# A change to a kernel

A Trainium2 kernel in raw Bass. Each change is traced through the code before it is run; then its result is given, and at the end why.

## The inputs

From the reference program:

~~~python
kernel_name = 'mk_gnn_resnorm_d4_gnn_r8_887f20'
~~~

The reference program's inputs, by name, type and shape:

~~~text
x: float32 [1250, 1024]
src: int32 [21250]
dst: int32 [21250]
L0_gnn_qmask: float32 [50, 60, 2]
L0_gnn_W1: float32 [1024, 512]
L0_gnn_b1: float32 [512]
L0_gnn_gate_w: float32 [4, 1024, 1]
L0_gnn_gate_b: float32 [4, 1]
L1_gnn_W_self0: float32 [1024, 1024]
L1_gnn_W_neigh0: float32 [1024, 1024]
L1_gnn_b0: float32 [1024]
L1_gnn_W_self1: float32 [1024, 1024]
L1_gnn_W_neigh1: float32 [1024, 1024]
L1_gnn_b1: float32 [1024]
L2_gnn_W: float32 [1024, 1024]
L2_gnn_a: float32 [1, 2048]
L3_gnn_W: float32 [1024, 1024]
L3_gnn_b: float32 [1024]
~~~

## The kernel

This version passes the check below. Parts that the changes do not touch are left out, as marked.

~~~python
import numpy as np
import concourse.bass as bass
from concourse import mybir
from contextlib import ExitStack
from dataclasses import dataclass
from itertools import accumulate
N, D, E = 1250, 1024, 21250
T = 125
NT = N // T
NC = E // T
HW = 512
PER = E // N
MARGIN = 250
RING = 8
BATCH = 10
# ... lines 16 to 21 left out
WIN = [(max(0, (T * c - MARGIN) // PER), min(N - 1, (T * c + T - 1 + MARGIN) // PER)) for c in range(NC)]
SPAN = [[b for b in range(NB) if BLOCK[b][0] <= hi and lo < BLOCK[b][1]] for lo, hi in WIN]
C_FIRST = [min(c for c in range(NC) if b in SPAN[c]) for b in range(NB)]
C_LAST = [max(c for c in range(NC) if b in SPAN[c]) for b in range(NB)]
# ... lines 26 to 28 left out
X_AT = [X_FROM + u * (NC - X_FROM) // X_UNITS for u in range(X_UNITS)]
X_END = [X_AT[8 * n + 7] for n in range(8)]
# ... lines 31 to 41 left out
    def wait_ge(self, sem, v):
        if v > self.seen.get(id(sem), 0):
            self.eng.wait_ge(sem, v)
            self.seen[id(sem)] = v
# ... lines 46 to 68 left out
def numbered(*kinds):
    at = [j for j, job in enumerate(JOBS) if job.kind in kinds]
    return at, {j: i for i, j in enumerate(at)}
# ... lines 72 to 77 left out
for _j, _job in enumerate(JOBS):
    if _job.w >= 0:
        LAST_X[_job.w] = _j
FIRST_X = {h: next(j for j, job in enumerate(JOBS) if job.w == h) for h in LAST_X}
# ... lines 82 to 94 left out
FI = {j: i for i, j in enumerate(FJ)}
PJ = [j for j, job in enumerate(JOBS) if job.kind in ("gate", "att", "kept", "loop") or job.second]
PI = {j: i for i, j in enumerate(PJ)}
J0 = {k: next(j for j, job in enumerate(JOBS) if job.kind == "gate" and job.layer == k) for k in range(4)}
# ... lines 99 to 126 left out
for _j, _job in enumerate(JOBS):
# ... lines 128 to 133 left out
ATT = [_j for _j, _job in enumerate(JOBS) if _job.kind == "att"]
# ... lines 135 to 165 left out
def banks():
    idle, had, held, bank, before = list(range(6)), [None] * 6, {}, {}, {}
    for j, job in enumerate(JOBS):
        if job.kind == "x1":
            b = 4 + j % 2
            bank[j], before[j], had[b] = b, had[b], j
            continue
        b = idle.pop(0)
        bank[j], before[j] = b, had[b]
        had[b] = j
        if job.kind in ("mean", "self"):
# ... lines 177 to 179 left out
            else:
                idle += [bank[other], b] if JOBS[other].kind == "mean" else [b, bank[other]]
                had[bank[other]] = had[b] = j
        else:
            idle.append(b)
    return bank, before
BANK, BEFORE = banks()
PARTNER = {}
for _j, _job in enumerate(JOBS):
    if _job.second:
        PARTNER[_j] = next(i for i, o in enumerate(JOBS) if o.kind in ("mean", "self") and o.kind != _job.kind
                           and (o.d, o.half, o.layer) == (_job.d, _job.half, _job.layer))
W2_AT = {}
for _j, _job in enumerate(JOBS):
    if _job.layer == 1 and _job.half == 0 and (_job.kind == "self" or (_job.kind == "z" and _job.d > 3)):
        W2_AT[_j] = len(W2_AT)
def r_uses():
    of, by, n = {}, {}, 0
    for j, job in enumerate(JOBS):
# ... lines 199 to 210 left out
def tail_groups():
    of, all_ = {}, [6 + i % 2 for i in range(3 * NT + 1)]
    amid = {}
    for j, job in enumerate(JOBS):
# ... lines 215 to 245 left out
STORE = {j: i for i, j in enumerate(STORES)}
def gnn_program(nc, xT, x, es, ed, win, W1, b1, gw, gb, Ws0, Wn0, b0, Ws1, Wn1, bb1, W2, a2, W3, b3, out):
    f32, fr, bf, f16 = mybir.dt.float32, mybir.dt.float32r, mybir.dt.bfloat16, mybir.dt.float16
    i16, i32 = mybir.dt.int16, mybir.dt.int32
# ... lines 250 to 254 left out
    a_d = dram("a_d", (NT, 128, NT * T), i16)
    at_d = dram("at_d", (NT, 128, NT * T), i16)
# ... lines 257 to 270 left out
    with ctx:
        def sb(name, shape, dt, c=None):
            return (c or ctx).enter_context(nc.sbuf_tensor(name, shape, dt))
        def sem(name):
            return ctx.enter_context(nc.semaphore(name))
        te, ve, ac, po, sy = nc.tensor, nc.vector, nc.scalar, nc.gpsimd, nc.sync
# ... lines 277 to 289 left out
        DIS, D3 = DR[:, 0, :], DR[:, 1, :]
        DEGI = sb("DEGI", [T, NT], f32)
        sm = sb("sm", [128, 16], f32)
        flags = sb("flags", [1, 2], i32)
        WC = sb("WC", [128, 2, 8], f32)
        WP = sb("WP", [128, 2, 2, 8], f32)
        GB = sb("GB", [128, 4], f32)
        PQ = [[sb(f"P{i}", [T, NT], f32), sb(f"Q{i}", [T, NT], f32)] for i in range(2)]
        RS = sb("RS", [T, NT], f32)
        st = sb("st", [T, NT, 12], f32)
        mv = sb("mv", [T, NT, 6], f32)
        bank = [ctx.enter_context(nc.psum_tensor(f"bank{i}", [128, HW], f32)) for i in range(8)]
        Zh = sb("Zh", [T, NT, HW], fr)
        Zl = sb("Zl", [T, NT, HW], fr)
        GF = sb("G", [128, NT, HW], f32)
        G = GF[0:T, :, :]
        GW = sb("GW", [128, 2, D], f32)
        B = sb("B", [128, HW], f32)
        GSF = sb("GSF", [128, D], bf)
        GS, GS2 = GSF[0:T, :], GSF[:, 0:HW]
        Mh = [sb("Mh0", [T, NT, T], fr)]
        Ml = [sb("Ml0", [T, NT, T], fr)]
        TF = [sb(f"Tt{i}", [128, NT * T], f32) for i in range(2)]
        Tt = [t[0:T, :].rearrange("p (a c) -> p a c", c=T) for t in TF]
        ArF = [sb(f"Ar{i}", [128, NT, T], i16) for i in range(2)]
        Ar = [t[0:T, :, :] for t in ArF]
        PB = sb("PB", [T, NT, T], f32)
# ... lines 317 to 329 stand in the diff
        AT16 = [sb(f"AT16{i}", [128, NT, T], i16, ca) for i in range(2)]
        A16 = [t[0:T, :, :] for t in AF16]
        ca.close()
        Mh += [sb(f"Mh{i}", [T, NT, T], fr) for i in (1, 2)]
        Ml += [sb(f"Ml{i}", [T, NT, T], fr) for i in (1, 2)]
        RF = [sb(f"R{i}", [128, HW], f32) for i in range(4)]
        UF = [sb(f"U{i}", [128, HW], f32) for i in range(2)]
        R, U = [r[0:T, :] for r in RF], [u[0:T, :] for u in UF]
        XB = sb("XO", [128, 2 * D], f32)
        XF = [XB[:, i * D:(i + 1) * D] for i in range(2)]
        XO = [t[0:T, :] for t in XF]
        T3 = [TF[0][:], TF[1][:], XB[:, 0:NT * T]]
        Tt.append(XB[0:T, 0:NT * T].rearrange("p (a c) -> p a c", c=T))
        XT = sb("XT", [128, 8, T], f32)
        ZA = [(Zh[:, n, :], Zl[:, n, :]) for n in range(NT)]
        ZB = [(wh[n][0:T, :], wl[n][0:T, :]) for n in range(NSLOT)] + [(t[0:T, 0:HW], t[0:T, HW:2 * HW]) for t in XL]
        STG = [ws[0][:], ws[1][:]] + [TF[i // 2][:, (i % 2) * HW:(i % 2) * HW + HW] for i in range(4)] + [u[:] for u in UF] + \
            [GW[:, 1, f * HW:(f + 1) * HW] for f in range(2)]
        d_edge, d_gb, d_b = sem("d_edge"), sem("d_gb"), sem("d_b")
        d_stage = [sem(f"d_stage{i}") for i in range(10)]
        d_xs = [sem(f"d_xs{i}") for i in range(2)]
        d_ar = [sem(f"d_ar{i}") for i in range(2)]
        d_t = [sem(f"d_t{i}") for i in range(2)]
        d_m = [sem(f"d_m{i}") for i in range(3)]
        d_r = [sem(f"d_r{i}") for i in range(4)]
        d_gw = [sem(f"d_gw{i}") for i in range(2)]
        d_yl = [sem(f"d_yl{i}") for i in range(2)]
# ... lines 357 to 363 left out
        s_pad, s_p, s_zz = sem("s_pad"), sem("s_p"), sem("s_zz")
        s_pool0, s_flag, s_a16, s_ok, s_ol, s_ch, s_ev = (sem(n) for n in (
            "s_pool0", "s_flag", "s_a16", "s_ok", "s_ol", "s_ch", "s_ev"))
# ... lines 367 to 408 left out
        def build_over(q):
            q.wait_ge(s_ch, NC)
# ... lines 411 to 437 left out
        def slab_split(q, g):
            if on_pool(g):
                q.wait_ge(s_wlp, pool_slabs(g))
            else:
                q.wait_ge(s_wlv, g + 1 - pool_slabs(g))
        def stage_free(q, g):
# ... lines 444 to 449 left out
            if o is not None:
                slab_split(q, o)
# ... lines 452 to 457 left out
        def h_of(f, d):
            return next(j for j, job in enumerate(JOBS) if job.layer == 1 and job.second and (job.half, job.d) == (f, d))
        def u_free(q, j):
            prev = [o for o in PJ if o < j and (JOBS[o].kind in ("att", "kept", "loop") or JOBS[o].second)]
            if len(prev) < 2:
                for g in range(8, 16):
                    if staging(g) > 5:
                        slab_split(q, g)
# ... lines 466 to 469 left out
        def sync_program(_):
            q = Waiter(sy)
            def stage(g):
                h, k = divmod(g, 8)
                stage_free(q, g)
                sy.dma_start(STG[staging(g)], WHALF[h][k * 128:(k + 1) * 128, :]).then_inc(d_stage[staging(g)], 16)
            def load_bias(src, last):
                if last is not None:
                    q.wait_ge(s_post, PI[last] + 1)
                sy.dma_start(B[:], src.rearrange("(o c) -> o c", o=1).partition_broadcast(128)
                             .rearrange("p o c -> p (o c)")).then_inc(d_b, 16)
            def load_gate(k):
                if k == 1:
                    for g in range(6, 8):
                        slab_split(q, g)
# ... lines 485 to 488 left out
                sy.dma_start(GW[:, k % 2, :], gw[k].rearrange("c o -> o c").partition_broadcast(128)
                             .rearrange("p o c -> p (o c)")).then_inc(d_gw[k % 2], 16)
            def load_r(i, src):
                r_release(q, i - 4)
                sy.dma_start(RF[i % 4][:], src).then_inc(d_r[i % 4], 16)
            def load(j):
                job = JOBS[j]
                if job.kind in ("x1", "z", "self"):
# ... lines 497 to 507 left out
                    sy.dma_start(xs[i % 2][:], src.rearrange("p (k n) -> p k n", k=8)).then_inc(d_xs[i % 2], 16)
# ... lines 509 to 518 left out
                if job.kind == "kept":
                    t_release(q, T_BEFORE[j])
                    m_stored(q, ATT[job.d])
                    sy.dma_start(TF[t_slot(j)][:], m_d[job.d]).then_inc(d_t[t_slot(j)], 16)
# ... lines 523 to 538 left out
                sy.dma_start(ArF[i % 2][:], src).then_inc(d_ar[i % 2], 16)
            def store_left(d):
                q.wait_ge(s_pu, d + 1)
                q.wait_ge(d_ul[d % 2], 16 * (d // 2))
                sy.dma_start(ul_d[d], UF[d % 2][:]).then_inc(d_ul[d % 2], 16)
            def late(j):
                job = JOBS[j]
                if j == LAST_GATE + 2:
                    q.wait_ge(s_post, PI[J0[3]])
                    for i in range(2):
                        sy.dma_start(GW[:, i, :], a2[0:1, i * D:(i + 1) * D].partition_broadcast(128)
                                     .rearrange("p o c -> p (o c)")).then_inc(d_gw[i], 16)
                if j in W2_AT:
# ... lines 552 to 554 left out
                    sy.dma_start(RF[i % 4][:], W2[k * 128:(k + 1) * 128, h * HW:(h + 1) * HW]).then_inc(d_r[i % 4], 16)
                    return
                if j + 2 < NJ and JOBS[j + 2].kind == "att":
                    o = j + 2
                    q.wait_ge(s_mul, e_done(o))
                    sy.dma_start(m_d[JOBS[o].d], T3[t_slot(o)]).then_inc(d_m[JOBS[o].d % 3], 16)
# ... lines 561 to 568 left out
                    if d == 0:
                        store_left(NT - 1)
                    load_r(R_OF[j][0], x[d * T:d * T + 128, HW:D])
                elif job.kind == "gate" and job.layer == 3:
                    q.wait_ge(d_ul[d % 2], 16 * (d // 2 + 1))
                    load_r(R_OF[j][0], ul_d[d])
                elif R_OF[j]:
                    L = {2: 0, 3: 1, 4: 2}[job.layer]
                    x_stored(q, fin_of(L, d))
                    load_r(R_OF[j][0], x_d[L][d][:, f * HW:(f + 1) * HW])
            def result(j):
                if finishes(j) != 3:
                    return
                d, r = JOBS[j].d, R[R_OF[j][0] % 4]
                q.wait_ge(s_xr, d + 1)
                o = out[d * T:(d + 1) * T, HW:D]
                sy.dma_start(o[0:120, :], r[0:120, :]).then_inc(d_or[0], 16)
                sy.dma_start(o[120:T, :], r[120:T, :]).then_inc(d_or[1], 16)
            def store_x1(d):
                q.wait_ge(s_g, d + 1)
                q.wait_ge(d_yl[d % 2], 16 * (d // 2))
                sy.dma_start(yl_d[d], GF[:, d, :]).then_inc(d_yl[d % 2], 16)
            def store_counts(b):
                q.wait_ge(s_a16, b + 1)
                q.wait_ge(d_a[b % 2], 16 * (b // 2))
                sy.dma_start(a_d[b].rearrange("p (a c) -> p a c", c=T), AF16[b % 2][:]).then_inc(d_a[b % 2], 16)
                q.wait_ge(s_te, at_group(b, 2) + 1)
# ... lines 596 to 602 stand in the diff
            load(1)
            sy.dma_start(GB[:], gb.rearrange("k o -> o k").partition_broadcast(128).rearrange("p o k -> p (o k)")) \
                .then_inc(d_gb, 16)
            load_bias(b1, None)
            load_gate(0)
            load_gate(1)
            for b in range(NT):
                if b + 2 < NT:
                    load(b + 2)
                store_counts(b)
                if b == NT - 3:
                    load(J0[0])
                    load(J0[0] + 1)
            for d in range(NT - 1):
                store_x1(d)
            for j in range(NT - 1, NJ + 3):
                if j == J0[3]:
                    build_over(q)
                if j < NJ:
                    late(j)
                if j == J0[0]:
                    store_x1(NT - 1)
                for i in LOAD_AT.get(j, []):
                    if i >= 2:
                        load(i)
                for g in STAGE_AT.get(j, []):
                    stage(g)
# ... lines 630 to 634 left out
        def tensor_program(_):
            q = Waiter(te)
            big = {}
            def x_part(j, k, upper=True):
                job, i = JOBS[j], XI[j]
                o = bank[BANK[j]][0:T, :]
# ... lines 641 to 647 left out
                slab_split(q, g)
                if upper:
                    te.matmul(o, xh[i % 2][:, k, :], wh[s][:], start=(k == 0), stop=False)
                te.matmul(o, xh[i % 2][:, k, :], wl[s][:], start=False, stop=False)
                m = te.matmul(o, xl[i % 2][:, k, :], wh[s][:], start=False, stop=(k == 7))
                if k == 7:
                    m.then_inc(s_mm, 1)
            def x0_upper(k):
                q.wait_ge(s_xh, 1)
                q.wait_ge(s_wh, k + 1)
                te.matmul(bank[BANK[0]][0:T, :], xh[0][:, k, :], wh[k][:], start=(k == 0), stop=False)
# ... lines 659 to 663 left out
            def attention_row(j):
# ... lines 665 to 671 left out
                te.matmul(bank[b][0:T, 0:T], PQ[0][1][:, d:d + 1].to_broadcast([T, T]), ident[0:T, 0:T],
                          start=True, stop=True).then_inc(s_tt, 1)
            def at_part(b, n):
# ... lines 675 to 678 left out
                    q.wait_ge(s_te, i - 1)
                for k in range(u, w):
                    m = te.transpose(bank[6 + i % 2][0:T, (k - u) * T:(k - u + 1) * T], Af[b % 2][:, k, :],
                                     ident[0:T, 0:T])
                m.then_inc(s_tt, 1)
            def rows(i, b, which):
                q.wait_ge(s_q, which.stop)
                for n, d in enumerate(which):
                    m = te.matmul(bank[b][0:T, n * T:(n + 1) * T], PQ[0][0][:, d:d + 1].to_broadcast([T, T]),
                                  ident[0:T, 0:T], start=True, stop=True)
                m.then_inc(s_tt, 1)
            def first_rows():
                q.wait_ge(s_p, 4)
                q.wait_ge(s_te, ROW_GROUP - 1)
                rows(ROW_GROUP, 6 + ROW_GROUP % 2, range(0, 4))
            def zeroed(b, stop):
                w = NT * (BLOCK[b][1] - BLOCK[b][0])
                if b >= 4 and not stop:
                    q.wait_ge(s_ev, b - 3)
                return te.matmul(bank[b % 4][0:T, 0:w], zz[0:T, 0:T], zz[0:T, 0:w], start=not stop, stop=stop)
            def chunk(c):
                lo_, hi_ = WIN[c]
                q.wait_ge(s_ol, c // BATCH + 1)
                q.wait_ge(s_ok, c + 1)
                for b in SPAN[c]:
                    if c == C_FIRST[b] and b >= 4:
# ... lines 705 to 715 stand in the diff
                q.wait_ge(s_flag, 2)
                v = te.value_load(flags[0:1, 0:1], min_val=0, max_val=T)
                before = dict(q.seen)
                with te.If(v < 1):
                    for c in range(NC):
                        chunk(c)
                        if c in X0_AT:
                            x0_upper(X0_AT.index(c))
                        for u in range(X_UNITS):
                            if X_AT[u] == c:
                                x_part(u // 8, u % 8, u >= 8)
                        for b in range(NT - 1):
                            for n in range(3):
                                if c == C_LAST[3 * b + 2] + 4 + 2 * n:
                                    at_part(b, n)
                        if c == C_LAST[3 * NT - 4] + 10:
                            first_rows()
                after, q.seen = q.seen, before
                with te.Else():
                    te.sem_inc(gP, 1)
                    for t in range(NT):
                        for b in range(3 * t, 3 * t + 3):
                            zeroed(b, False)
                            w = NT * (BLOCK[b][1] - BLOCK[b][0])
# ... lines 740 to 746 stand in the diff
                            for n in range(3):
                                at_part(t, n)
                        if t == NT - 2:
                            first_rows()
                        if t < 8:
                            x_product(t)
                q.seen = {k: min(n, after.get(k, 0)) for k, n in q.seen.items()}
                for k in range(4):
                    x_part(8, k)
                for n in range(3):
                    at_part(NT - 1, n)
                for k in range(4, 8):
                    x_part(8, k)
            def m_product(j):
                job, i = JOBS[j], MI[j] % 3
                o = bank[BANK[j]][0:T, :]
                z = NT * z_generation(job)
                bank_free(q, j)
                full = job.kind in ("gate", "att", "kept")
                order = LAST_ORDER if j == LAST_GATE else range(NT)
                for n, s in enumerate(order):
                    part = m_done(j) - (j in MSPLIT and s < blocks_of(j, EARLY).stop)
                    zh, zl = z_tile(z + s)
                    q.wait_ge(s_mh, part)
                    q.wait_ge(s_zh, z + s + 1)
                    q.wait_ge(s_zl, z + s + 1)
                    te.matmul(o, Mh[i][:, s, :], zh, start=(n == 0), stop=False)
                    if full:
                        te.matmul(o, Mh[i][:, s, :], zl, start=False, stop=False)
                        q.wait_ge(s_ml, part)
                        m = te.matmul(o, Ml[i][:, s, :], zh, start=False, stop=(n == NT - 1))
                    else:
                        if s == NT - 1:
                            q.wait_ge(s_ml, part)
                            with te.If(big["v"] > 0):
                                for r in range(NT):
                                    te.matmul(o, Ml[i][:, r, :], z_tile(z + r)[0], start=False, stop=False)
                        m = te.matmul(o, Mh[i][:, s, :], zl, start=False, stop=(s == NT - 1))
# ... lines 785 to 789 left out
            def row_sums(j):
# ... lines 791 to 795 left out
                for c in range(NT // 2):
                    m = te.matmul(bank[6 + d % 2][0:T, 0:1], GW[0:T, d % 2, c * T:(c + 1) * T], ones[0:T, 0:1],
                                  start=(c == 0), stop=(c == NT // 2 - 1))
                m.then_inc(s_row, 1)
            def tail(j):
# ... lines 801 to 803 left out
                for i, what, b in GROUPS[j]:
# ... lines 805 to 813 left out
                    if what == "row":
                        q.wait_ge(s_post, PI[j] + 1)
                        col = PQ[(job.layer + 1) % 2][0]
                        te.matmul(bank[b][0:T, 0:T], col[:, job.d:job.d + 1].to_broadcast([T, T]), ident[0:T, 0:T],
                                  start=True, stop=True).then_inc(s_tt, 1)
                        continue
                    if what == "wc":
                        q.wait_ge(s_wc, 1)
                        a, g = divmod(job.d, 2)
                        for k in range(4):
                            m = te.matmul(bank[b][:, k * 128:(k + 1) * 128],
                                          WC[:, a, 4 * g + k:4 * g + k + 1].to_broadcast([128, 128]), ident[:, :],
# ... lines 826 to 834 left out
                    for k in range(4):
                        m = te.transpose(bank[b][:, k * T:(k + 1) * T], src[:, (4 * n + k) * 128:(4 * n + k + 1) * 128],
# ... lines 837 to 840 left out
            for j in range(NT - 1, NJ + 3):
# ... lines 842 to 852 left out
                if j == J0[0]:
                    q.wait_ge(s_flag, 3)
                    q.wait_ge(s_g, NT)
                    te.matmul(bank[5][0:1, 0:1], sm[0:T, 3:4], ones[0:T, 0:1], start=True, stop=True).then_inc(s_row, 1)
                if j == J0[0] + 4:
                    q.wait_ge(s_flag, 4)
                    big["v"] = te.value_load(flags[0:1, 1:2], min_val=0, max_val=T)
        def scalar_program(_):
            q = Waiter(ac)
            def slab(g):
# ... lines 863 to 868 left out
                ac.copy(wh[g % NSLOT][:], STG[staging(g)]).then_inc(s_wh, 1)
            def first(j):
                job = JOBS[j]
                if job.kind in ("x1", "z", "self"):
                    i = XI[j]
                    q.wait_ge(d_xs[i % 2], 16 * (i // 2 + 1))
                    if i >= 2:
                        q.wait_ge(s_mm, XJ[i - 2] + 1)
                    ac.copy(xh[i % 2][:], xs[i % 2][:]).then_inc(s_xh, 1)
                    return
                i = MI[j]
                if i >= 3:
                    q.wait_ge(s_mm, MJ[i - 3] + 1)
                if job.kind in ("gate", "att"):
                    q.wait_ge(s_mul, e_done(j))
                    src = Tt[t_slot(j)]
                elif job.kind == "kept":
                    q.wait_ge(d_t[t_slot(j)], 16 * (job.d // 2 + 1))
                    src = Tt[t_slot(j)]
                else:
                    a = AI[j]
                    q.wait_ge(d_ar[a % 2], 16 * (a // 2 + 1))
                    if job.kind == "loop":
                        q.wait_ge(s_diag, NT * job.half + job.d + 1)
                    src = Ar[a % 2]
                ac.copy(Mh[i % 3][:], src[:]).then_inc(s_mh, 1)
            def first_part(j, part):
# ... lines 896 to 899 left out
                ac.copy(Mh[MI[j] % 3][:, blocks, :], Tt[t_slot(j)][:, blocks, :]).then_inc(s_mh, 1)
            def tanh(j, blocks):
# ... lines 902 to 905 left out
                q.wait_ge(s_pad, 6)
                for s in range(blocks.start, blocks.stop):
                    q.wait_ge(s_q, NT * k + s + 1)
                    m = ac.activation(t[:, s, :], PB[:, d, :], ACT.Tanh, bias=PQ[k % 2][1][:, s:s + 1])
# ... lines 910 to 914 left out
            def sums(j):
# ... lines 916 to 918 left out
                if d < 2:
                    for g in range(72, 80):
                        slab_split(q, g)
# ... lines 922 to 927 left out
                for s in range(NT):
                    m = ac.activation(t[:, s, :], PB[:, d, :], ACT.Identity, bias=PQ[0][0][:, s:s + 1])
                m.then_inc(s_sum, 1)
            def exps(j):
                q.wait_ge(s_leak, JOBS[j].d + 1)
                ac.activation(Tt[t_slot(j)], Tt[t_slot(j)], ACT.Exp, scale=-1.0).then_inc(s_exp, 1)
            def z_upper(i, n, src, scale):
                if scale is None:
                    ac.copy(z_tile(i)[0], src).then_inc(s_zh, 1)
                else:
                    ac.activation(z_tile(i)[0], src, ACT.Copy, scale=scale[:, n:n + 1]).then_inc(s_zh, 1)
            def post(j):
# ... lines 940 to 943 left out
                elif job.kind == "z":
                    q.wait_ge(s_mm, j + 1)
                    z_upper(z_index(job), d, bank[BANK[j]][0:T, :], D3 if job.layer == 4 else None)
# ... lines 947 to 950 left out
                elif job.layer == 1 and job.second:
                    q.wait_ge(s_post, PI[j] + 1)
                    ac.activation(U[d % 2], U[d % 2], ACT.Relu).then_inc(s_relu, 1)
                elif job.kind in ("att", "kept"):
# ... lines 955 to 957 left out
                    p = bank[BANK[j]][0:T, :]
                    ac.activation(U[0], p, ACT.Relu, scale=RS[:, d:d + 1]).then_inc(s_elu, 1)
                    ac.activation(U[1], p, ACT.Exp, scale=RS[:, d:d + 1]).then_inc(s_elu, 1)
            def apply(j):
# ... lines 962 to 971 left out
                q.wait_ge(s_pad, 8)
# ... lines 973 to 981 left out
                chain("a", ac.activation(X[:, 0:HW], left, ACT.Identity, bias=m[:, 5:6], scale=m[:, 3:4]))
                ac.activation(X[:, HW:D], right, ACT.Identity, bias=m[:, 5:6], scale=m[:, 3:4]).then_inc(s_xo, 1)
                q.wait_ge(s_own["a"], own["a"])
                q.wait_ge(s_xo, i + 1)
                ac.dma_start(x_d[f][JOBS[j].d], XF[i % 2][:]).then_inc(d_xo[i % 2], 16)
            def result(j):
# ... lines 988 to 991 left out
                ac.activation(G[:, d, :], G[:, d, :], ACT.Identity, bias=mv[:, d, 5:6], scale=mv[:, d, 3:4]) \
# ... lines 993 to 995 left out
                ac.dma_start(o[0:120, :], G[0:120, d, :]).then_inc(d_ol[0], 16)
                ac.dma_start(o[120:T, :], G[120:T, d, :]).then_inc(d_ol[1], 16)
            def tail(j):
# ... lines 999 to 1001 left out
                for i, what, b in GROUPS[j]:
                    q.wait_ge(s_tt, i + 1)
                    if what == "wc":
                        a, g = divmod(job.d, 2)
                        q.wait_ge(s_w2, 16)
                        ac.copy(GW[:, a, g * HW:(g + 1) * HW], bank[b][:]).then_inc(s_te, 1)
# ... lines 1008 to 1011 left out
                    if what == "row":
                        ac.activation(PB[:, job.d, :], bank[b][0:T, 0:T], ACT.Identity,
# ... lines 1014 to 1017 left out
                    ac.copy(XT[:, 4 * n:4 * n + 4, :], bank[b][:, 0:4 * T].rearrange("p (a c) -> p a c", c=T)) \
                        .then_inc(s_te, 1)
                    n += 1
                if n:
# ... lines 1022 to 1027 left out
                    ac.dma_start(dst, XT[:, 0:4 * n, :]).then_inc(d_xt, 16)
            def attention_row(j):
# ... lines 1030 to 1033 left out
                ac.copy(PB[:, JOBS[AMID_AT[j]].d, :], bank[b][0:T, 0:T]).then_inc(s_te, 1)
            def z_first(d):
                q.wait_ge(s_g, d + 1)
                q.wait_ge(s_deg, 2 if d < 5 else 4)
                z_upper(d, d, G[:, d, :], DIS)
            def rows(b, which):
                n = len(which)
                q.wait_ge(d_gb, 16)
                ac.activation(PB[:, which.start:which.stop, :], bank[b][0:T, 0:n * T].rearrange("p (a c) -> p a c", c=T),
                              ACT.Identity, bias=GB[0:T, 0:1]).then_inc(s_te, 1)
            def counts(t):
                for n, (u, w) in enumerate(CUTS):
                    b = 3 * t + n
                    q.wait_ge(s_ch, C_LAST[b] + 1)
                    if t >= 2 and n == 0:
                        q.wait_ge(s_tt, at_group(t - 2, 2) + 1)
                        q.wait_ge(s_a16, t - 1)
                    ac.activation(Af[t % 2][:, :, u:w], bank[b % 4][0:T, 0:NT * (w - u)].rearrange("p (i s) -> p s i", s=NT),
                                  ACT.Copy).then_inc(s_ev, 1)
                if t >= 2:
                    q.wait_ge(d_a[t % 2], 16 * (t // 2))
                q.wait_ge(s_ev, 3 * t + 3)
                q.wait_ge(s_pad, 2)
                ac.copy(A16[t % 2], Af[t % 2][:]).then_inc(s_a16, 1)
            def counts_turned(t):
                for n, (u, w) in enumerate(COLS3):
                    i = at_group(t, n)
                    q.wait_ge(s_tt, i + 1)
                    if t >= 2 and n == 0:
                        q.wait_ge(d_at[t % 2], 16 * (t // 2))
# ... lines 1064 to 1070 stand in the diff
            first(0)
            for g in range(8):
# ... lines 1073 to 1082 stand in the diff
                if t == 8:
                    for d in range(3, 5):
                        z_first(d)
                    q.wait_ge(s_tt, ROW_GROUP + 1)
                    rows(6 + ROW_GROUP % 2, range(0, 4))
            tanh(J0[0], blocks_of(J0[0], EARLY))
            first_part(J0[0], EARLY)
            for d in range(5, NT - 1):
                z_first(d)
            tanh(J0[0] + 1, blocks_of(J0[0] + 1, EARLY))
            build_over(q)
            for j in range(NT - 1, NJ + 3):
                attention_row(j)
                if j in TAIL_FIRST:
                    tail(j - 3)
                for i in FIRST_AT.get(j, []):
                    if i in MSPLIT:
                        first_part(i, EARLY)
                    elif i not in ESPLIT:
                        first(i)
                if j in EXP_AT:
                    exps(EXP_AT[j])
                if j == LAST_GATE:
                    for g in range(8, 16):
                        slab(g)
                if j - 2 < NJ:
                    apply(j - 2)
# ... lines 1110 to 1113 left out
                if j + 1 in MSPLIT:
# ... lines 1115 to 1117 left out
                    first(j + 2)
# ... lines 1119 to 1126 left out
        def vector_program(_):
# ... lines 1128 to 1185 left out
            def row_scale(j):
                d = JOBS[j].d
                q.wait_ge(s_row, 2 + d + 1)
                chain("v", ve.tensor_scalar(RS[:, d:d + 1], bank[6 + d % 2][0:T, 0:1], 1e-5, None, ALU.add))
# ... lines 1190 to 1251 left out
            def post(j):
                job = JOBS[j]
                d = job.d
                p = bank[BANK[j]][0:T, :]
# ... lines 1256 to 1279 left out
                elif job.kind in ("mean", "self"):
# ... lines 1281 to 1286 left out
                    pa, ps = bank[BANK[pa]][0:T, :], bank[BANK[ps]][0:T, :]
# ... lines 1288 to 1358 left out
            def x1_post(d):
# ... lines 1360 to 1365 left out
                ve.tensor_tensor(G[:, d, :], bank[BANK[d]][0:T, :], B[0:T, :], ALU.add).then_inc(s_g, 1)
# ... lines 1367 to 1373 left out
            def large_known():
                q.wait_ge(s_row, 2)
                ve.tensor_copy(flags[0:1, 1:2], bank[5][0:1, 0:1]).then_inc(s_flag, 1)
                q.wait_ge(s_flag, 4)
                big["v"] = ve.value_load(flags[0:1, 1:2], min_val=0, max_val=T)
            def prologue():
                ve.memset(zz[:], 0.0).then_inc(s_zz, 1)
                q.wait_ge(d_edge, 48)
                chain("v", ve.tensor_copy(ef[:], ei[:]))
                mine()
                chain("v", ve.tensor_tensor(wt[:, 0, :], wn_[:, 0, :], ef[:, 1, :], ALU.subtract))
                chain("v", ve.tensor_tensor(wt[:, 1, :], ef[:, 1, :], wn_[:, 1, :], ALU.subtract))
                mine()
                chain("v", ve.reduce_max(sm[0:T, 0:1], wt[:].rearrange("p a c -> p (a c)"), AXX))
                mine()
                ve.tensor_scalar(sm[0:T, 1:2], sm[0:T, 0:1], 0.0, None, ALU.is_gt).then_inc(s_flag, 1)
                chain("v", ve.tensor_scalar(hi[:], ef[:, 0, :], 1.0 / T, -62.0 / T, ALU.mult, ALU.add))
                mine()
                chain("v", ve.tensor_scalar(lo[:], hi[:], 12582912.0, None, ALU.add))
                mine()
                chain("v", ve.tensor_scalar(hi[:], lo[:], -12582912.0, None, ALU.add))
                mine()
                q.wait_ge(s_row, 1)
                ve.tensor_copy(flags[0:1, 0:1], bank[7][0:1, 0:1]).then_inc(s_flag, 1)
                chain("v", ve.scalar_tensor_tensor(lo[:], hi[:], -float(T), ef[:, 0, :], ALU.mult, ALU.add))
                chain("v", ve.scalar_tensor_tensor(key[:], ef[:, 1, :], float(NT), hi[:], ALU.mult, ALU.add))
                mine()
# ... lines 1401 to 1415 stand in the diff
                n = NT * (WIN[c][1] + 1 - WIN[c][0])
                ve.tensor_scalar(oK[c % RING][:, 0:n], iot[:, 0:n], kb[:, c:c + 1], None, ALU.is_equal).then_inc(s_ok, 1)
            def build():
                q.wait_ge(s_flag, 2)
                v = ve.value_load(flags[0:1, 0:1], min_val=0, max_val=T)
                before, mark = dict(q.seen), dict(own)
                with ve.If(v < 1):
                    for c in range(HEAD, NC):
                        if c % BATCH == 0:
                            low_part(c // BATCH)
                        key_part(c)
                        for g in range(8):
                            if c == X_AT[g] - 6:
                                slab(g)
                        for n in range(NT - 1):
# ... lines 1431 to 1437 stand in the diff
                        if c in (150, 155, 160):
                            d = (150, 155, 160).index(c)
                            z_lower(d, d, G[:, d, :], DIS)
                after, q.seen = q.seen, before
                own.update(mark)
                with ve.Else():
                    q.wait_ge(s_ol, 1)
                    q.wait_ge(s_ok, HEAD)
                    for g in range(8):
                        slab(g)
                    second(0)
                    for t in range(NT):
                        for b in range(3 * t, 3 * t + 3):
                            w = NT * (BLOCK[b][1] - BLOCK[b][0])
# ... lines 1452 to 1458 stand in the diff
                        if t < 8:
                            second(t + 1)
                        if t < 7:
                            x1_post(t)
                        if t == 5:
                            degrees(0, 5)
                        if t == 8:
                            for d in range(3):
                                z_lower(d, d, G[:, d, :], DIS)
                q.seen = {k: min(n, after.get(k, 0)) for k, n in q.seen.items()}
                x1_post(7)
                second(NT - 1)
                for d in range(3, 5):
                    z_lower(d, d, G[:, d, :], DIS)
                degrees(5, NT)
                times(J0[0], EARLY)
                x1_post(8)
                second_part(J0[0], EARLY)
                large()
                for d in range(5, NT - 1):
                    z_lower(d, d, G[:, d, :], DIS)
                times(J0[0] + 1, EARLY)
            def degrees(u, w):
                q.wait_ge(s_te, at_group(w - 1, 2) + 1)
                chain("v", ve.reduce_sum(DEG[:, u:w], DEG3[:, u:w, :], AXX))
                mine()
                chain("v", ve.tensor_scalar(DD[:, 0, u:w], DEG[:, u:w], 1.0, None, ALU.max))
# ... lines 1486 to 1536 left out
        def gpsimd_program(_):
            q = Waiter(po)
            def mine():
                q.wait_ge(s_own["p"], own["p"])
            def rsqrt(o, v, tmp, exponent):
                chain("p", po.tensor_tensor(o, v, exponent, ALU.pow))
                mine()
                chain("p", po.tensor_tensor(tmp, o, o, ALU.mult))
                mine()
                chain("p", po.tensor_tensor(tmp, tmp, v, ALU.mult))
                mine()
                chain("p", po.tensor_scalar(tmp, tmp, -0.5, 1.5, ALU.mult, ALU.add))
                mine()
                return po.tensor_tensor(o, o, tmp, ALU.mult)
            def slab(g):
                q.wait_ge(s_wh, g + 1)
                po.tensor_tensor(wl[g % NSLOT][:], STG[staging(g)], wh[g % NSLOT][:].bitcast(f32), ALU.subtract) \
                    .then_inc(s_wlp, 1)
            def ahead(j):
# ... lines 1556 to 1561 left out
                if job.layer == 1:
# ... lines 1563 to 1565 left out
                    po.tensor_tensor(UF[d % 2][:], RF[r[0] % 4][:], RF[r[1] % 4][:], ALU.add).then_inc(s_pu, 1)
                else:
                    q.wait_ge(s_zl, 3 * NT + d + 1)
                    q.wait_ge(s_post, PI[j] + 1)
                    po.tensor_tensor(G[:, d, :], R[r[0] % 4], G[:, d, :], ALU.add).then_inc(s_pu, 1)
            def second(j):
                job = JOBS[j]
                if job.kind != "att":
                    return
                d, t = job.d, Tt[t_slot(j)]
                s = GW[0:T, d % 2, 0:5 * T].rearrange("p (a c) -> p a c", c=T)
                q.wait_ge(s_mul, e_done(j))
                if d >= 2:
                    q.wait_ge(s_row, 2 + d - 1)
                po.tensor_tensor(s, t[:, 0:5, :], t[:, 5:10, :], ALU.add).then_inc(s_half, 1)
            def soon(j):
                if finishes(j) is None:
                    return
                i = FI[j]
                m = mv[:, JOBS[j].d, :]
                if i >= NT:
                    q.wait_ge(s_xo, i - NT + 1)
                q.wait_ge(s_post, PI[j] + 1)
                chain("p", rsqrt(m[:, 3:4], m[:, 2:3], m[:, 4:5], half[0:T, 0:1]))
                mine()
                po.tensor_scalar(m[:, 5:6], m[:, 0:1], m[:, 3:4], -1.0, ALU.mult, ALU.mult).then_inc(s_rstd, 1)
            def rsqrt_degrees(u, w, n):
                q.wait_ge(s_deg, n)
                rsqrt(DR[:, :, u:w], DD[:, :, u:w], DT[:, :, u:w], half[0:T, :].rearrange("p (a c) -> p a c", a=2)[:, :, u:w]) \
# ... lines 1595 to 1600 stand in the diff
                             pattern=[[-1, 128]], channel_multiplier=1).then_inc(s_pool0, 1)
            po.memset(ones[:], 1.0).then_inc(s_pool0, 1)
            chain("p", po.memset(half[:], -0.5))
            mine()
# ... lines 1605 to 1615 stand in the diff
                for i in FIRST_AT.get(j, []):
                    second(i)
                if j == J0[0]:
                    build_over(q)
                    q.wait_ge(s_deg, 4)
                    for i, t in enumerate(XF):
                        po.memset(t[96:128, :], 0.0).then_inc(s_pad, 1)
                        q.wait_ge(s_pad, 7 + i)
                if j == LAST_GATE:
                    for g in range(8, 16):
                        if on_pool(g):
                            slab(g)
                for g in SLAB_AT.get(j, []):
                    if on_pool(g):
                        slab(g)
                if j < NJ:
                    ahead(j)
                    soon(j)
        block = ctx.enter_context(nc.Block())
        block.tensor(tensor_program)
        block.vector(vector_program)
        block.scalar(scalar_program)
        block.gpsimd(gpsimd_program)
        block.sync(sync_program)
_OUTS = [((N, D), "float32")]
def kernel(**inputs):
    import numpy as _np
    import concourse.bacc as _bacc
    from concourse import mybir as _mybir
    from concourse.bass_utils import run_bass_kernel_spmd as _run
# ... lines 1646 to 1652 stand in the diff
        "x": _np.pad(x, ((0, 3), (0, 0))),
        "es": get["src"].reshape(NC, T).T,
        "ed": get["dst"].reshape(NC, T).T,
        "win": win,
        "W1": get["L0_gnn_W1"], "b1": get["L0_gnn_b1"], "gw": get["L0_gnn_gate_w"], "gb": get["L0_gnn_gate_b"],
        "Ws0": get["L1_gnn_W_self0"], "Wn0": get["L1_gnn_W_neigh0"], "b0": get["L1_gnn_b0"],
        "Ws1": get["L1_gnn_W_self1"], "Wn1": get["L1_gnn_W_neigh1"], "bb1": get["L1_gnn_b1"],
        "W2": get["L2_gnn_W"], "a2": get["L2_gnn_a"], "W3": get["L3_gnn_W"], "b3": get["L3_gnn_b"],
    }
    args, named = [], {}
    for name, a in arrays.items():
        a = _np.ascontiguousarray(a)
        named[f"in_{name}"] = a
        args.append(nc.dram_tensor(f"in_{name}", a.shape, _mybir.dt.from_np(a.dtype), kind="ExternalInput").ap())
    o = nc.dram_tensor("out_0", _OUTS[0][0], _mybir.dt.float32, kind="ExternalOutput").ap()
    gnn_program(nc, *args, o)
    r = _run(nc, [named], core_ids=[0])
    return r.results[0]["out_0"]
~~~

## The check

Each version is built for the chip and then run in the instruction-level simulator with its race detector on. The run must end, and the outputs must be finite and agree with the reference within bounds. A version can fail by a data race, a semaphore race, a deadlock, NaN or inf, wrong values, a read of memory that it has not written, or a refusal by the build. The simulator fills memory that was never written with NaN and refuses most reads of bytes that still belong to an earlier tile.

## Change 1, to the kernel above

~~~diff
--- before.py
+++ after.py
@@ -317,13 +317,14 @@
         ca = ExitStack()
         ei = sb("ei", [T, 2, NC], i32, ca)
         ef = sb("ef", [T, 2, NC], f32, ca)
-        wn_ = sb("wn_", [T, 3, NC], f32, ca)
+        wn_ = sb("wn_", [T, 3, NC], i16, ca)
         wt = sb("wt", [T, 2, NC], f32, ca)
         hi, lo, key, kb = (sb(n, [T, NC], f32, ca) for n in ("hi", "lo", "key", "kb"))
         lo16 = sb("lo16", [T, NC], f16, ca)
         iot = sb("iot", [T, KEYS], f16, ca)
         oK = [sb(f"oK{i}", [T, KEYS], bf, ca) for i in range(RING)]
-        oL = [sb(f"oL{i}", [T, BATCH, T], bf, ca) for i in range(2)]
+        oL = [sb(f"oL{i}", [T, T, BATCH], bf, ca) for i in range(2)]
+        place = sb("place", [T, T, BATCH], f16, ca)
         zz = sb("zz", [128, HW], bf, ca)
         Af = [sb(f"Af{i}", [T, NT, T], f32, ca) for i in range(2)]
         AF16 = [sb(f"A16{i}", [128, NT, T], i16, ca) for i in range(2)]
@@ -596,7 +597,7 @@
                 q.wait_ge(d_at[b % 2], 16 * (b // 2))
                 sy.dma_start(at_d[b].rearrange("p (a c) -> p a c", c=T), AT16[b % 2][:]).then_inc(d_at[b % 2], 16)
             sy.dma_start(ei[:, 0, :], es).then_inc(d_edge, 16)
-            sy.dma_start(ei[:, 1, :], ed).then_inc(d_edge, 16)
+            sy.dma_start(wn_[:], win.rearrange("p (a c) -> p a c", a=3)).then_inc(d_edge, 16)
             load(0)
             for g in range(8):
                 stage(g)
@@ -705,11 +706,11 @@
                         q.wait_ge(s_ev, b - 3)
                     u, w = max(lo_, BLOCK[b][0]), min(hi_ + 1, BLOCK[b][1])
                     m = te.matmul(bank[b % 4][0:T, NT * (u - BLOCK[b][0]):NT * (w - BLOCK[b][0])],
-                                  oL[c // BATCH % 2][:, c % BATCH, :], oK[c % RING][:, NT * (u - lo_):NT * (w - lo_)],
+                                  oL[c // BATCH % 2][:, :, c % BATCH], oK[c % RING][:, NT * (u - lo_):NT * (w - lo_)],
                                   start=(c == C_FIRST[b]), stop=(c == C_LAST[b]), skip_group_check=True)
                 m.then_inc(s_ch, 1)
             def build():
-                q.wait_ge(s_pool0, 3)
+                q.wait_ge(s_pool0, 4)
                 q.wait_ge(s_zz, 1)
                 q.wait_ge(s_flag, 1)
                 te.matmul(bank[7][0:1, 0:1], sm[0:T, 1:2], ones[0:T, 0:1], start=True, stop=True).then_inc(s_row, 1)
@@ -740,7 +741,7 @@
                             with te.Fori(0, NC) as c:
                                 te.wait_ge(gS, 2)
                                 te.sem_clear(gS)
-                                te.matmul(bank[b % 4][0:T, 0:w], oL[0][:, 0, :], oK[0][:, 0:w], start=False,
+                                te.matmul(bank[b % 4][0:T, 0:w], oL[0][:, :, 0], oK[0][:, 0:w], start=False,
                                           stop=False).then_inc(gP, 1)
                             zeroed(b, True).then_inc(s_ch, C_LAST[b] - (C_LAST[b - 1] if b else -1))
                         if t < NT - 1:
@@ -1064,7 +1065,7 @@
                     q.wait_ge(s_pad, 4)
                     ac.activation(AT16[t % 2][0:T, u:w, :], bank[6 + i % 2][0:T, 0:(w - u) * T]
                                   .rearrange("p (a c) -> p a c", c=T), ACT.Copy, accum_out=DEG3[:, t, n:n + 1]).then_inc(s_te, 1)
-            ac.dma_start(wn_[:], win.rearrange("p (a c) -> p a c", a=3)).then_inc(d_edge, 16)
+            ac.dma_start(ei[:, 1, :], ed).then_inc(d_edge, 16)
             q.wait_ge(s_zz, 1)
             for n in range(NT):
                 ac.copy(GF[96:128, n, :], zz[96:128, :]).then_inc(s_zz, 1)
@@ -1073,10 +1074,15 @@
                 slab(g)
             first(1)
             for t in range(NT):
-                if t >= 2:
-                    first(t)
                 counts(t)
+                if 2 <= t + 1 < NT:
+                    first(t + 1)
                 counts_turned(t)
+                if t == 1:
+                    q.wait_ge(s_pad, 4)
+                    slab_split(q, 5)
+                    for i in range(2):
+                        ac.copy(TF[i][96:128, :], zz[96:128, 0:1].to_broadcast([32, NT * T])).then_inc(s_pad, 1)
                 if t == 7:
                     for d in range(3):
                         z_first(d)
@@ -1401,15 +1407,15 @@
                 chain("v", ve.tensor_copy(lo16[:], lo[:]))
                 chain("v", ve.tensor_tensor(kb[:], key[:], wn_[:, 2, :], ALU.subtract))
                 mine()
-                q.wait_ge(s_pool0, 1)
+                q.wait_ge(s_pool0, 2)
                 low_part(0)
                 for c in range(HEAD):
                     key_part(c)
             def low_part(i):
                 if i >= 2:
                     q.wait_ge(s_ch, BATCH * (i - 1))
-                ve.tensor_tensor(oL[i % 2][:], lo16[:, BATCH * i:BATCH * (i + 1)].unsqueeze(2).to_broadcast([T, BATCH, T]),
-                                 iot[:, 0:T].unsqueeze(1).to_broadcast([T, BATCH, T]), ALU.is_equal).then_inc(s_ol, 1)
+                ve.tensor_tensor(oL[i % 2][:], lo16[:, BATCH * i:BATCH * (i + 1)].unsqueeze(1).to_broadcast([T, T, BATCH]),
+                                 place[:], ALU.is_equal).then_inc(s_ol, 1)
             def key_part(c):
                 if c >= RING:
                     q.wait_ge(s_ch, c - RING + 1)
@@ -1431,7 +1437,7 @@
                             if c == X_AT[8 * n] - 8 if n < 8 else c == NC - 8:
                                 second(n)
                         for n in range(7):
-                            if c == X_END[n] + 4:
+                            if c == X_END[n] + RING:
                                 x1_post(n)
                         if c == C_LAST[14] + 12:
                             degrees(0, 5)
@@ -1452,7 +1458,7 @@
                             with ve.Fori(0, NC) as c:
                                 ve.wait_ge(gP, 1)
                                 ve.sem_clear(gP)
-                                ve.tensor_scalar(oL[0][:, 0, :], iot[:, 0:T], lo[:, bass.ds(c, 1)], None,
+                                ve.tensor_scalar(oL[0][:, :, 0], iot[:, 0:T], lo[:, bass.ds(c, 1)], None,
                                                  ALU.is_equal).then_inc(gS, 1)
                                 ve.tensor_scalar(oK[0][:, 0:w], iot[:, 0:w], float(NT * BLOCK[b][0]), key[:, bass.ds(c, 1)],
                                                  ALU.add, ALU.is_equal).then_inc(gS, 1)
@@ -1595,6 +1601,8 @@
                     .then_inc(s_deg, 1)
             po.iota(iot[:], [[1, KEYS]], base=0, channel_multiplier=0, allow_small_or_imprecise_dtypes=True) \
                 .then_inc(s_pool0, 1)
+            po.iota(place[:], [[1, T], [0, BATCH]], base=0, channel_multiplier=0, allow_small_or_imprecise_dtypes=True) \
+                .then_inc(s_pool0, 1)
             chain("p", po.memset(ident[:], 0.0))
             mine()
             po.affine_select(out=ident[:], in_=ident[:], compare_op=ALU.not_equal, fill=1.0, base=0,
@@ -1605,11 +1613,6 @@
             for i, t in enumerate(AF16 + AT16):
                 po.memset(t[96:128, :, :], 0.0).then_inc(s_pad, 1)
                 q.wait_ge(s_pad, i + 1)
-            for i, t in enumerate(TF):
-                for g in range(2 + 2 * i, 4 + 2 * i):
-                    slab_split(q, g)
-                po.memset(t[96:128, :], 0.0).then_inc(s_pad, 1)
-                q.wait_ge(s_pad, 5 + i)
             rsqrt_degrees(0, 5, 1)
             rsqrt_degrees(5, NT, 3)
             for j in range(NT - 1, NJ + 3):
@@ -1646,7 +1649,7 @@
     nc = _bacc.Bacc("TRN2", target_bir_lowering=False, num_devices=1)
     get = {k: _np.asarray(v) for k, v in inputs.items()}
     x = get["x"]
-    win = _np.array([[lo for lo, hi in WIN], [hi for lo, hi in WIN], [NT * lo for lo, hi in WIN]], _np.float32)
+    win = _np.array([[lo for lo, hi in WIN], [hi for lo, hi in WIN], [NT * lo for lo, hi in WIN]], _np.int16)
     win = _np.tile(win.reshape(1, 3 * NC), (T, 1))
     arrays = {
         "xT": x.reshape(NT, T, 8, 128).transpose(0, 3, 2, 1).reshape(NT, 128, 8 * T),
~~~

### Trace

1. Hunks in order.
 - `wn_` goes f32 to i16; `oL` goes [T, BATCH, T] to [T, T, BATCH]; new f16 buffer `place` [T, T, BATCH].
 - Sync queue loads `wn_` where it loaded `ei[:, 1, :]`.
 - TensorE `chunk` reads `oL[..][:, :, c % BATCH]`; `build` waits `s_pool0` 4; the fallback reads `oL[0][:, :, 0]`.
 - ScalarE queue loads `ed`. In its `t` loop, `first(t + 1)` sits between `counts(t)` and `counts_turned(t)`, and at t == 1 it pads `TF` and increments `s_pad` twice.
 - VectorE waits `s_pool0` 2, `low_part` compares with `place`, `x1_post` moves to `X_END[n] + RING`, and the fallback writes `oL[0][:, :, 0]`.
 - GpSimd gains an iota into `place` and loses the `TF` memsets with their `slab_split` waits.
 - Host `win` becomes int16.

2. Window table. The largest `NT * lo` is below 12500, inside int16, and both DMA sides are int16, so no cast occurs. The three loads still add 48 to `d_edge`, and `prologue` waits 48 before any compute on them. VectorE computes in fp32 after converting, and these integers are exact. Nothing is lost.

3. One-hot layout. `low_part` writes element [p, m, k] = (lo16[p, 10i + k] == place[p, m, k]), and `place` has pattern [[1, T], [0, BATCH]], so it equals m. The matmul takes column k = c % 10, 125 elements at step 10 along the partition, with dim 0 still the partition. For c = 0, 85 and 169 the indices are 0, 5 and 9. The product is the same, and the fallback writes and reads the same slice 0.

4. Who writes `place` before its read? GpSimd queues `iot` and then `place`, each incrementing `s_pool0`; VectorE waits 2 before `low_part(0)`. TensorE raises its wait from 3 to 4, which covers the two iotas, the select on `ident` and the memset of `ones`. The count closes.

5. Space. `place` costs 2500 bytes per partition and `wn_` gives back 1020, so the scoped area grows by about 1,500 bytes. The totals include allocations left out of the print, so no sum can be formed. The later buffers of the same area are taken up behind `build_over`, whose printed wait is `s_ch` NC; every `low_part` feeds a chunk, so reads of `place` precede it.

6. Pads. The ScalarE copies wait `s_pad` 4, so GpSimd's four increments come first. `slab_split(q, 5)` is the newest of slabs 2 to 5; how slabs divide is partly left out. The increments give 5 and 6, and `tanh` waits 6. GpSimd reaches its 7 and 8 only after `s_deg` 4, which follows `s_te` of the last turned groups, later on the ScalarE FIFO than the copies. The source `zz[96:128, 0:1]` was zeroed over 128 partitions. No ambiguous count appears.

7. `x1_post` later: does a bank get reused too early? `x1` jobs alternate over banks 4 and 5. Post n moves from +4 to +8 chunks after the product ends. A later product that waits for its bank to be freed begins about one product after, roughly 18 chunks on. VectorE's `key_part(c)` waits `s_ch` c - 7, so VectorE at c = X_END + 8 asks for chunks through X_END, and the product's last unit follows that chunk on TensorE. The added distance stays inside the gap.

8. The reordering in ScalarE. Sequence now: `counts(t)`, `first(t+1)`, `counts_turned(t)`. For t+1 >= 2, `first` holds
 `q.wait_ge(s_mm, XJ[i - 2] + 1)`,
 so `first(t+1)` waits `s_mm` >= t, the end of x product t - 1. The increment is on TensorE's `x_part` with k == 7, at chunk `X_END[t-1]`. Question: must TensorE first pass something that needs `counts_turned(t)`?

9. TensorE issues `at_part(b, n)` at `c == C_LAST[3 * b + 2] + 4 + 2 * n`, and it holds `q.wait_ge(s_te, i - 1)`: group i reuses bank 6 + i % 2, so group i - 2 must be evacuated. For n = 2, group i - 2 is `at_group(b, 0)`, evacuated by `counts_turned(b)`, now behind `first(b+1)`. The requirement is therefore X_END[b-1] <= C_LAST[3b+2] + 8.

10. Values. Block 3b+2 ends at node 125(b+1). lo = (125c - 250)//17 is below that up to c = 17(b+1) + 1, giving `C_LAST` = 17b + 18 and `at_part(b, 2)` at 17b + 26. `X_UNITS` is left out, but `u // 8` covers products 0 to 7 in the loop and product 8 is issued after it, so it is 64. Then X_END[n] = X_FROM + (8n+7)(170 - X_FROM)//64.
 - b = 1: with X_FROM around 20, X_END[0] is 36 against 43, which closes.
 - b = 4: X_END[3] is 92 against 94, which closes.
 - b = 8: X_END[7] is at least 167 for every X_FROM >= 0, against 162.

11. The b = 8 case independent of X_FROM. C_LAST[26]: at c = 155, lo = 19125//17 = 1125, not below 1125, so the last chunk is 154; `at_part(8, 2)` is at c = 162. `first_rows` is at 164, so the row group is number 27 and `at_group(8, 2)` is 26. TensorE waits `s_te` >= 25, meaning group 24 = (8, 0) has been evacuated. ScalarE is in `first(9)`, before `counts_turned(8)`, waiting `s_mm` >= 8. The eighth increment is unit 63, at c >= 167, behind the blocked transpose on an in-order queue.

12. Could another increment release either side? `s_mm` during the build comes only from x products, one per product. `s_te` for groups comes only from ScalarE's evacuations, and ScalarE is a strict FIFO, as the Trainium skill's PSUM page states. No other engine can raise group 24. For b = 7 the same holds: X_END[6] is at least 146 against 145, so the stop comes even earlier.

13. The old order ran `counts_turned(7)` before `first(8)`, so group (7, 0) was released before the `s_mm` wait and no cycle existed. In the fallback, `x_product(t - 1)` is issued before iteration t, so that branch has no such cycle; the windowed branch is what data inside the windows takes, and the windows are built to fit it.

14. Weighing: layout, dtype, pads and `place` close on their waits. The cycle between ScalarE's `first(t+1)` and TensorE's `at_part(t, 2)` does not depend on timing, and is met by t = 7 at the latest. The forecast is a deadlock during the count build.

Verdict before the run: it deadlocks (chance of passing: 7 in 100).

### Result

The version deadlocked.

~~~text
DeadlockException: Deadlock detected!
simulate(): machine quiescent with 26 timeline(s) still parked — deadlock:
  core 0 I-10513: parked on SemWait { wait: SyncWait { sync_type: semaphore, id: 151, ant_name: Some("s_ch"), wait_mode: sem_ge_imm, wait_value: Some(130), wait_reg: None }, receive_overhead_ns: 7 }
  core 0 I-14053: parked on SemWait { wait: SyncWait { sync_type: semaphore, id: 169, ant_name: Some("s_mm"), wait_mode: sem_ge_imm, wait_value: Some(6), wait_reg: None }, receive_overhead_ns: 8 }
  core 0 I-16663: parked on SemWait { wait: SyncWait { sync_type: semaphore, id: 153, ant_name: Some("s_deg"), wait_mode: sem_ge_imm, wait_value: Some(3), wait_reg: None }, receive_overhead_ns: 35 }
  core 0 I-17466: parked on SemWait { wait: SyncWait { sync_type: semaphore, id: 172, ant_name: Some("s_te"), wait_mode: sem_ge_imm, wait_value: Some(21), wait_reg: None }, receive_overhead_ns: 0 }
[cut]
~~~

## Trying a fix

Step 9 found the cycle. ScalarE's `s_mm` 6 is `first(7)` at t = 6; sync's `s_te` 21 is `store_counts(6)`, VectorE's `s_ch` 130 `key_part(137)`. TensorE's line is cut, likely `at_part(6, 2)`. A repair must put `first` after the previous `counts_turned`.

~~~diff
--- before.py
+++ after.py
@@ -1075,7 +1075,7 @@
             first(1)
             for t in range(NT):
+                if t >= 2:
+                    first(t)
                 counts(t)
-                if 2 <= t + 1 < NT:
-                    first(t + 1)
                 counts_turned(t)
                 if t == 1:
~~~

ScalarE now evacuates every group of `counts_turned(t)`, and issues `z_first` at t = 7, before waiting for an x product, so the transposes no longer depend on a later product. The new layout, `place`, the pads and the later `x1_post` stay. A race or wrong value in the later phases could have been hidden by the stop, chiefly around the `TF` pads; `s_pad` counts still close, so passing is likely. Chance of passing: 86 in 100.

The patched version passed the check.

The pass confirms that the old order of `first` removes the deadlock; the patched version was not run on a chip. It cures the fault with more order than needed, giving up the early `first(t + 1)` on every trip. "A repair must" is too strong: ScalarE's stop in `first(7)` shows that the early `first(t + 1)` got past t = 1 to 5. "before waiting for an x product" is false: `first(t)` waits for product t-2 first. `s_te` 21 as `store_counts(6)` assumes left-out group numbers.

## Why change 1 failed

The deciding rule comes from the code's waits and the in-order queues: a wait may not stand before an evacuation that the producer's queue needs before it can post the awaited increment. The Trainium skill's PSUM page calls ScalarE strict FIFO and has matmuls start in program order. Before the change, `first(t)` followed `counts_turned(t - 1)` for every t from 2 on. A chip would hang as well (not run).

The trace in hindsight. The forecast was right. Steps 8 and 9 decided it, and step 11 proved the breach at b = 8 for every X_FROM, 167 against 162, given the 64 units that step 10 inferred. The X_FROM of about 20 was a guess at a left-out line; with it X_END[5] is 130 against 128, which matches the message's stop at t = 6, inside step 14's bound of t = 7. The slab split in step 6 and the space in step 5 also rested on left-out lines. The patched version keeps the pads and `place`, and its pass settles both for the simulator.

To carry over. When a wait is moved ahead of an evacuation on an in-order engine, compare the point where the producer's queue posts that wait's increment with the point where the same queue needs the evacuation. Do it for every trip, since the two schedules here drift apart and only later trips close the cycle.
